# A change to a kernel

A Trainium2 kernel in raw Bass. Each change is traced through the code before it is run; then its result is given, and at the end why.

## The kernel

This version passes the check below. Parts that the changes do not touch are left out, as marked.

~~~python
from contextlib import ExitStack
import concourse.bass as bass
import concourse.mybir as mybir
# ... lines 4 to 9 stand in the diff
P = 128
HD = 64
NF = 128
HG = 4
NCHUNK = 16
UNIT = 4
TU = UNIT * P
EV = HD + 1
LN_EPS = 1e-5
EPS = 1e-6
def build(nc, x, Wq, Wk, Wv, Wo, W_feat, Wr1, br1, Wr2, br2, Ws1, bs1, Ws2, bs2, We1, be1, We2, be2, out):
    T, C = x.shape[1], x.shape[2]
    H = Wq.shape[1] // HD
    NG = H // HG
    GW = HG * HD
    NU = NCHUNK // UNIT
# ... lines 26 to 35 stand in the diff
        def sem(name):
            return ctx.enter_context(nc.semaphore(name))
        x_sb = sb("x_sb", [P, NCHUNK, C])
        xn = sb("xn", [P, NCHUNK, C])
        xT_hi = sb("xT_hi", [P, T], F32R)
        xT_lo = sb("xT_lo", [P, T], F32R)
        ident = sb("ident", [P, P])
# ... lines 43 to 46 left out
        w_raw = sb("w_raw", [P, 3, GW])
        w_hi = sb("w_hi", [P, 3, GW], F32R)
# ... lines 49 to 71 stand in the diff
        top = sb("top", [P, NCHUNK, 8])
        top_at = sb("top_at", [P, NCHUNK, 8], U32)
        top_e = sb("top_e", [P, NCHUNK, 2])
# ... lines 75 to 92 stand in the diff
        w_in = [sem("wq_in"), sem("wk_in"), sem("wv_in")]
        wo_in, wf_in = sem("wo_in"), sem("wf_in")
        r_in, b_in, e2_in, bd_in = sem("r_in"), sem("b_in"), sem("e2_in"), sem("bd_in")
        e1_in = [sem("e1_in0"), sem("e1_in1")]
        out_done = sem("out_done")
        consts_done = sem("consts_done")
        bd_zero = sem("bd_zero")
        half_done = sem("half_done")
        eps_done, rstd_done = sem("eps_done"), sem("rstd_done")
        r_split = sem("r_split")
        w_hi_done = [sem("wq_hi_done"), sem("wk_hi_done"), sem("wv_hi_done")]
        w_split = [sem("wq_split"), sem("wk_split"), sem("wv_split")]
        hi_done = sem("hi_done")
        e1_split = sem("e1_split")
# ... lines 107 to 111 left out
        w_done, wt_ready, wt_done = sem("w_done"), sem("wt_ready"), sem("wt_done")
        proj_ready, q_copied, q_squared = sem("proj_ready"), sem("q_copied"), sem("q_squared")
        feat_ready, phi_done = sem("feat_ready"), sem("phi_done")
        score_ready, masked = sem("score_ready"), sem("masked")
# ... lines 116 to 144 stand in the diff
                sp.dma_start(x_sb[:, u * UNIT:(u + 1) * UNIT, :], x_d[:, u * UNIT:(u + 1) * UNIT, :]).then_inc(x_in[u], 16)
            for j, (src, arrived) in enumerate(((Wq, w_in[0]), (Wk, w_in[1]), (Wv, w_in[2]))):
                sp.dma_start(w_raw[:, j, :], src[:, 0:GW]).then_inc(arrived, 16)
            sp.wait_ge(bd_zero, 1)
            sp.dma_start(wr1[:, 0:R], Wr1).then_inc(r_in, 16)
# ... lines 150 to 171 stand in the diff
            for u in range(NU):
                sp.wait_ge(res_done, u + 1)
                sp.dma_start(out_d[:, u * UNIT:(u + 1) * UNIT, :], x_sb[:, u * UNIT:(u + 1) * UNIT, :]).then_inc(out_done, 16)
            sp.wait_ge(out_done, 16 * NU)
        @block.gpsimd
        def _(pool):
            nc.gpsimd.memset(ident[:, :], 0.0).then_inc(consts_done, 1)
            nc.gpsimd.memset(minus_half[:, :], -0.5)
# ... lines 180 to 193 stand in the diff
            nc.gpsimd.tensor_tensor(rstd[:, :], rstd[:, :], minus_half[:, :], ALU.pow).then_inc(rstd_done, 1)
            splits = [0]
            def split(hi, lo, raw):
                nc.gpsimd.tensor_copy(hi, raw).then_inc(hi_done, 1)
                splits[0] += 1
# ... lines 199 to 211 stand in the diff
                nc.tensor.matmul(dst, l_hi, r_hi, start=start, stop=False)
                nc.tensor.matmul(dst, l_hi, r_lo, start=False, stop=False)
                return nc.tensor.matmul(dst, l_lo, r_hi, start=False, stop=stop)
            pe.wait_ge(consts_done, 2)
            for u in range(NU):
                pe.wait_ge(xn_done, u + 1)
                for c in range(UNIT):
                    last = nc.tensor.transpose(bank[u][:, c * P:(c + 1) * P], xn[:, u * UNIT + c, :], ident[:, :])
                last.then_inc(xt_ready, 1)
            pe.wait_ge(r_split, 1)
# ... lines 222 to 228 stand in the diff
                    pe.wait_ge(rh_done, n // UNIT + 1)
                last = nc.tensor.matmul(bank[0][:, n * E:(n + 1) * E],
# ... lines 231 to 237 stand in the diff
                if attends:
                    if c == 0:
                        pe.wait_ge(phi_done, n * 2 + 2 * UNIT)
                    for h in range(HG):
# ... lines 242 to 249 left out
                def feature(h):
                    j = n + FEAT_AHEAD
                    s = (i + FEAT_AHEAD) % 2
                    if h == 0:
                        pe.wait_ge(q_squared, j + 1)
                    if not isinstance(j, int) or j > 0:
# ... lines 256 to 262 stand in the diff
                if attends and i > 0:
                    pe.wait_ge(st_done, g * (NCHUNK - 1) + i)
# ... lines 265 to 271 stand in the diff
                        pe.wait_ge(xlo_done, NU)
                    if b == 0 and t0 == 0:
                        pe.wait_ge(w_split[0], g + (i + PROJ_AHEAD) // NCHUNK + 1)
# ... lines 275 to 281 left out
                if attends:
                    pe.wait_ge(masked, n + 1)
                    if c == 0:
                        pe.wait_ge(v_done, n + UNIT)
                    for h in range(HG):
# ... lines 287 to 293 stand in the diff
                    for h in range(HG):
                        last = nc.tensor.matmul(STATE[:, h * EV:(h + 1) * EV], k_tok[:, h, :], v1[:, u, c, h, :],
                                                start=True, stop=True)
                    if i == 0:
# ... lines 298 to 304 stand in the diff
                    if i > -FEAT_AHEAD:
                        pe.wait_ge(v_done, n + FEAT_AHEAD)
                    last = mm3(VY[:, 0:GW], xT_hi[:, j * P:(j + 1) * P], xT_lo[:, j * P:(j + 1) * P],
                               w_hi[:, 2, :], w_lo[:, 2, :])
# ... lines 309 to 315 left out
            def output(g, i, dst):
                pe.wait_ge(yt_done, g * NCHUNK + (i + 1))
                for p in range(2):
                    last = nc.tensor.matmul(dst[:, 384:384 + C], yT[:, p, :], wo[:, bass.ds(g * 2 + p, 1), :],
                                            start=(p == 0), stop=(p == 1))
# ... lines 321 to 367 stand in the diff
                act.wait_ge(xt_ready, u + 1)
                nc.scalar.copy(xT_hi[:, u * TU:(u + 1) * TU], bank[u][:, :]).then_inc(xhi_done, 1)
            for j in range(3):
                act.wait_ge(w_in[j], 16)
                nc.scalar.copy(w_hi[:, j, :], w_raw[:, j, :]).then_inc(w_hi_done[j], 1)
            act.wait_ge(r_in, 64)
            for u in range(NU):
# ... lines 375 to 381 stand in the diff
                    act.wait_ge(w_in[j], g * 16 + 32)
                    act.wait_ge(vy_ready if j == 2 else proj_ready, g * NCHUNK + slots)
                    nc.scalar.copy(w_hi[:, j, :], w_raw[:, j, :]).then_inc(w_hi_done[j], 1)
                if 0 <= i < NCHUNK - 1:
                    act.wait_ge(ktok_ready, g * (NCHUNK - 1) + (i + 1))
                    nc.scalar.copy(k_tok[:, :, :], KTOK[:, :]).then_inc(ktok_done, 1)
                def features(h):
# ... lines 389 to 402 stand in the diff
                        act.wait_ge(yt_ready, n + 1)
                    if i == -FEAT_AHEAD:
                        act.wait_ge(consts_done, 5)
                    nc.scalar.copy(v1[:, (i + FEAT_AHEAD) // UNIT % 2, i % UNIT, :, 0:HD],
                                   VY[:, 0:GW].rearrange("p (h d) -> p h d", d=HD)).then_inc(v_done, 1)
                if i >= 0:
                    act.wait_ge(yt_ready, n + 1)
                    nc.scalar.copy(yT[:, :, :], VY[:, GW:2 * GW]).then_inc(yt_done, 1)
            def after(g):
                pass
            def between(i):
                if i == 2:
                    act.wait_ge(lgs_done, 1)
                    nc.scalar.activation(gate[:, :, :], gate[:, :, :], ACT.Exp).then_inc(ex_done, 1)
# ... lines 417 to 436 stand in the diff
            def link(ins):
                chain[0] += 1
                ins.then_inc(dve, 1)
                vec.wait_ge(dve, chain[0])
# ... lines 441 to 463 left out
            for j in range(3):
                vec.wait_ge(w_hi_done[j], 1)
                nc.vector.tensor_tensor(w_lo[:, j, :], w_raw[:, j, :], w_hi[:, j, :].bitcast(F32),
# ... lines 467 to 473 stand in the diff
                    vec.wait_ge(w_hi_done[j], g + 2)
                    nc.vector.tensor_tensor(w_lo[:, j, :], w_raw[:, j, :], w_hi[:, j, :].bitcast(F32),
                                            ALU.subtract).then_inc(w_split[j], 1)
# ... lines 477 to 484 stand in the diff
                    nc.vector.tensor_copy(stack[HD:P, s, 1, :], PROJ[HD:P, :]).then_inc(q_copied, 1)
                if i >= 0:
                    vec.wait_ge(outp_ready, n + 1)
# ... lines 488 to 507 left out
            def after(g):
                vec.wait_ge(st_ready, g * (NCHUNK + 1) + (NCHUNK + 1))
                gather(NCHUNK - 1, OUT)
            def bc(a, k=E):
                return a.unsqueeze(2).to_broadcast([P, NCHUNK, k])
            def between(i):
                if i == 1:
                    vec.wait_ge(lg_done, 1)
                    link(nc.vector.tensor_reduce(row1[:, :], gate[:, :, :], AX.X, ALU.max))
                    nc.vector.tensor_tensor(gate[:, :, :], gate[:, :, :], bc(row1[:, :]), ALU.subtract).then_inc(lgs_done, 1)
                if i == 3:
                    vec.wait_ge(ex_done, 1)
                    link(nc.vector.tensor_reduce(row1[:, :], gate[:, :, :], AX.X, ALU.add))
                    link(nc.vector.reciprocal(row1[:, :], row1[:, :]))
                    link(nc.vector.tensor_tensor(gate[:, :, :], gate[:, :, :], bc(row1[:, :]), ALU.mult))
                    for n in range(NCHUNK):
                        last = nc.vector.max(top[:, n, :], gate[:, n, :])
                    link(last)
                    nc.vector.tensor_tensor(row2[:, :], top[:, :, 1], top[:, :, 0], ALU.subtract).then_inc(d_done, 1)
                if i == 4:
                    for n in range(NCHUNK):
                        last = nc.vector.max_index(top_at[:, n, :], top[:, n, :], gate[:, n, :])
                    link(last)
                    link(nc.vector.tensor_copy(top_e[:, :, :], top_at[:, :, 0:2]))
                if i == 6:
# ... lines 533 to 568 stand in the diff
def kernel(**inputs):
# ... lines 570 to 577 left out
        args.append(nc.dram_tensor(name, a.shape, mybir.dt.from_np(a.dtype), kind="ExternalInput").ap())
    shape = arrays['L0_attn_x'].shape
# ... lines 580 to 582 left out
~~~

## The check

Each version is built for the chip and then run in the instruction-level simulator with its race detector on. The run must end, and the outputs must be finite and agree with the reference within bounds. A version can fail by a data race, a semaphore race, a deadlock, NaN or inf, wrong values, a read of memory that it has not written, or a refusal by the build. The simulator fills memory that was never written with NaN and refuses most reads of bytes that still belong to an earlier tile.

## Change 1, to the kernel above

~~~diff
--- before.py
+++ after.py
@@ -4,6 +4,7 @@
 F32 = mybir.dt.float32
 F32R = mybir.dt.float32r
 U32 = mybir.dt.uint32
+I32 = mybir.dt.int32
 ALU = mybir.AluOpType
 ACT = mybir.ActivationFunctionType
 AX = mybir.AxisListType
@@ -26,10 +27,15 @@
     R = Wr1.shape[1]
     E, _, I = We1.shape
     IB = I // P
-    NX = E + 1
-    assert T == NCHUNK * P and C == P and W_feat.shape == (HD, NF)
+    TOP = 2
+    TILES = TOP * NCHUNK + E - 1
+    SHIFT = P.bit_length() - 1
+    RING = 3
+    assert TILES % RING == 0 and T == NCHUNK * P and C == P and W_feat.shape == (HD, NF)
     x_d = x.rearrange("a (n p) c -> p (a n) c", p=P)
     out_d = out.rearrange("a (n p) c -> p (a n) c", p=P)
+    x_slots = nc.dram_tensor("x_slots", (TILES * P, C), F32, kind="Internal").ap()
+    y_slots = nc.dram_tensor("y_slots", (TILES * P, C), F32, kind="Internal").ap()
     with ExitStack() as ctx:
         def sb(name, shape, dt=F32):
             return ctx.enter_context(nc.sbuf_tensor(name, shape, dt))
@@ -49,23 +55,35 @@
         w_lo = sb("w_lo", [P, 3, GW], F32R)
         wo = sb("wo", [P, H * HD // P, C])
         wf_q = sb("wf_q", [P, 2, NF])
-        stack = sb("stack", [P, 2, 2, TU])
-        phi = sb("phi", [P, 2, 2, HG, TU])
+        area = sb("area", [P, 5 * HG * TU])
+        phi = area[:, 0:4 * HG * TU].rearrange("p (u a h t) -> p u a h t", u=2, a=2, h=HG)
+        stack = area[:, 4 * HG * TU:].rearrange("p (s h t) -> p s h t", s=2, h=2)
+        hr = area[0:R + 1, 0:T]
+        x_tiles = area[:, 0:TILES * C].rearrange("p (n c) -> p n c", c=C)
+        y_tiles = area[:, TILES * C:2 * TILES * C].rearrange("p (n c) -> p n c", c=C)
+        hid = area[:, TILES * C:TILES * C + 2 * I * UNIT].rearrange("p (s b t) -> p s b t", s=2, b=IB)
         v1 = sb("v1", [P, 2, UNIT, HG, EV])
-        causal = sb("causal", [P, HG, P])
-        probs = sb("probs", [P, HG, P])
-        k_tok = sb("k_tok", [P, HG, NF])
-        state = sb("state", [P, 2, HG, EV])
+        causal = sb("causal", [P, P])
         den = sb("den", [P, HG])
-        y = sb("y", [P, HG, HD])
-        yT = sb("yT", [P, 2, P])
+        places, used = {}, 0
+        for name, size in (("probs", HG * P), ("k_tok", HG * NF), ("state", 2 * HG * EV), ("y", HG * HD), ("yT", 2 * P)):
+            places[name] = slice(used, used + size)
+            used += size
+        small = sb("small", [P, used])
+        probs = small[:, places["probs"]].rearrange("p (h q) -> p h q", h=HG)
+        k_tok = small[:, places["k_tok"]].rearrange("p (h f) -> p h f", h=HG)
+        state = small[:, places["state"]].rearrange("p (s h e) -> p s h e", s=2, h=HG)
+        y = small[:, places["y"]].rearrange("p (h d) -> p h d", h=HG)
+        yT = small[:, places["yT"]].rearrange("p (b t) -> p b t", b=2)
+        h_tile = small[:, 0:RING * I].rearrange("p (s i) -> p s i", s=RING)
+        hT_tile = small[:, RING * I:(RING + 1) * I].rearrange("p (b t) -> p b t", b=IB)
         s_sum = sb("s_sum", [P, NCHUNK, C])
         wr1 = sb("wr1", [P, P])
-        wr1_hi = sb("wr1_hi", [P, P], F32R)
-        wr1_lo = sb("wr1_lo", [P, P], F32R)
+        xg_hi = sb("xg_hi", [P, RING, P], F32R)
+        xg_lo = sb("xg_lo", [P, RING, P], F32R)
+        wr1_hi, wr1_lo = xg_hi[:, 0, :], xg_lo[:, 0, :]
         br1_c = sb("br1_c", [R, 1])
         wr2 = sb("wr2", [R + 1, E])
-        hr = sb("hr", [R + 1, T])
         gate = sb("gate", [P, NCHUNK, E])
         row1 = sb("row1", [P, NCHUNK])
         row2 = sb("row2", [P, NCHUNK])
@@ -75,18 +93,34 @@
         tp = sb("tp", [P, 2, NCHUNK])
         iota_e = sb("iota_e", [P, NCHUNK, E])
         wtok = sb("wtok", [P, NCHUNK, E])
+        chosen = sb("chosen", [P, TOP, NCHUNK, E])
         wtmp = sb("wtmp", [P, NCHUNK, E])
+        before = sb("before", [P, P])
+        ones = sb("ones", [P, P])
+        ranks = sb("ranks", [P, 2, NCHUNK, E])
+        upto = sb("upto", [P, NCHUNK, E])
+        count_i = sb("count_i", [P, E], I32)
+        tiles_of = sb("tiles_of", [P, E])
+        tile_end = sb("tile_end", [P, E])
+        slot_base = sb("slot_base", [P, E])
+        slot_f = sb("slot_f", [P, TOP, NCHUNK])
+        slot = sb("slot", [P, TOP, NCHUNK], U32)
+        iota_t = sb("iota_t", [P, TILES, E - 1])
+        expert_f = sb("expert_f", [P, TILES])
+        expert = sb("expert", [P, TILES], I32)
         wtokT = sb("wtokT", [P, P])
         be2_bd = sb("be2_bd", [P, NCHUNK, C])
         bs2_b = sb("bs2_b", [P, C])
         e1_raw = sb("e1_raw", [P, 2, I])
-        e1_hi = sb("e1_hi", [P, NX, I], F32R)
-        e1_lo = sb("e1_lo", [P, NX, I], F32R)
-        e1_rows = sb("e1_rows", [P, P])
-        e1_b = sb("e1_b", [P, NX, IB])
-        e2 = sb("e2", [P, NX, IB, C])
-        hid = [phi[:, k // 2, k % 2, :, :] for k in range(3)]
+        e1_hi = sb("e1_hi", [P, E + 1, I], F32R)
+        e1_lo = sb("e1_lo", [P, E + 1, I], F32R)
+        s1_rows = sb("s1_rows", [P, P])
+        s1_b = sb("s1_b", [P, IB])
+        e1_b = sb("e1_b", [P, E, I])
+        e2 = sb("e2", [P, E + 1, IB, C])
         acc = xn
+        x_ring = e1_raw[:, 0, 0:RING * C].rearrange("p (s c) -> p s c", c=C)
+        got = e1_raw[:, :, :].rearrange("p a (b k c) -> p (a b) k c", b=2, k=TOP)
         bank = [ctx.enter_context(nc.psum_tensor(f"bank{i}", [P, 512], F32)) for i in range(8)]
         PROJ, VY, FEAT, SCORE, KTOK, OUT, STATE = bank[0], bank[1], bank[2:4], bank[4], bank[5], bank[6], bank[7]
         x_in = [sem(f"x_in{i}") for i in range(NU)]
@@ -116,29 +150,57 @@
         ktok_ready, ktok_done = sem("ktok_ready"), sem("ktok_done")
         outp_ready, y_done = sem("outp_ready"), sem("y_done")
         vy_ready, v_done, yt_ready, yt_done = sem("vy_ready"), sem("v_done"), sem("yt_ready"), sem("yt_done")
-        den_done, m_done, lgs_done = sem("den_done"), sem("m_done"), sem("lgs_done")
+        den_done, lgs_done = sem("den_done"), sem("lgs_done")
         st_ready, st_done, s_added = sem("st_ready"), sem("st_done"), sem("s_added")
+        chosen_done, rank_ready, rank_done, slots_done = sem("chosen_done"), sem("rank_ready"), sem("rank_done"), sem("slots_done")
+        experts_done, scattered, zeroed = sem("experts_done"), sem("scattered"), sem("zeroed")
+        xg_in = [sem(f"xg_in{i}") for i in range(RING)]
         h_ready, h_done = sem("h_ready"), sem("h_done")
         o_ready, o_done = sem("o_ready"), sem("o_done")
-        g_done, res_done = sem("g_done"), sem("res_done")
+        t_placed, t_ready, t_hi, t_lo = sem("t_placed"), sem("t_ready"), sem("t_hi"), sem("t_lo")
+        l1_ready, l1_biased, l1_done = sem("l1_ready"), sem("l1_biased"), sem("l1_done")
+        ht_ready, ht_done = sem("ht_ready"), sem("ht_done")
+        l2_ready, l2_done = sem("l2_ready"), sem("l2_done")
+        stored, gathered, combined = sem("stored"), [sem(f"gathered{i}") for i in range(4)], sem("combined")
+        g_done, m_done, res_done = sem("g_done"), sem("m_done"), sem("res_done")
         block = ctx.enter_context(nc.Block())
-        LAST = NG * NCHUNK
         FEAT_AHEAD, PROJ_AHEAD = 4, 5
-        def over_groups(eng, step, after, between=None):
-            for n in range(-PROJ_AHEAD, 0):
-                step(0, n)
-            with eng.Fori(0, NG - 1) as g:
+        def group_0(step, after, between):
+            for i in range(-PROJ_AHEAD, NCHUNK):
+                step(0, i, NCHUNK)
+                if i >= 0:
+                    between(i)
+            after(0)
+        def other_groups(eng, step, after, between):
+            end = NG * NCHUNK
+            for i in range(-PROJ_AHEAD, 0):
+                step(1, i, end)
+            with eng.Fori(1, NG - 1) as g:
                 for i in range(NCHUNK):
-                    step(g, i)
+                    step(g, i, end)
                 after(g)
             for i in range(NCHUNK):
-                step(NG - 1, i)
-                if between is not None:
-                    between(i)
+                step(NG - 1, i, end)
+                between(i)
             after(NG - 1)
-        def ahead(g, i, by):
-            return i + by >= 0 and not (isinstance(g, int) and g * NCHUNK + i + by >= LAST)
+        def ahead(g, i, by, end):
+            return i + by >= 0 and not (isinstance(g, int) and g * NCHUNK + i + by >= end)
+        def nothing(i):
+            pass
+        L1_AHEAD, X_AHEAD = 2, 3
+        def over_tiles(eng, turn):
+            for s in range(-X_AHEAD, 0):
+                turn(s, s % RING)
+            with eng.Fori(0, TILES // RING - 1) as r:
+                for k in range(RING):
+                    turn(r * RING + k, k)
+            for k in range(RING):
+                turn(TILES - RING + k, k)
+        def within(s, by):
+            return not isinstance(s, int) or 0 <= s + by < TILES
         RESPLIT = {9: (0, 14), 11: (1, 16), 12: (2, 16)}
+        GATE_STEP = 12
+        ZERO_DMAS = -(-TILES // NCHUNK)
         @block.sync
         def _(sp):
             for u in range(NU):
@@ -150,22 +212,36 @@
             sp.dma_start(br1_c[:, :], br1.rearrange("(r a) -> r a", a=1)).then_inc(r_in, 16)
             sp.dma_start(wr2[0:R, :], Wr2).then_inc(r_in, 16)
             sp.dma_start(wr2[R:R + 1, :], br2.rearrange("(a e) -> a e", a=1)).then_inc(r_in, 16)
-            sp.dma_start(e1_rows[0:IB, :], bs1.rearrange("(b p) -> b p", p=P)).then_inc(b_in, 16)
-            sp.dma_start(e1_rows[IB:NX * IB, :], be1.rearrange("e (b p) -> (e b) p", p=P)).then_inc(b_in, 16)
             sp.dma_start(wf_q[0:HD, 0, :], W_feat).then_inc(wf_in, 16)
             sp.dma_start(wf_q[HD:P, 1, :], W_feat).then_inc(wf_in, 16)
             sp.dma_start(wo[:, :, :], Wo.rearrange("(b p) c -> p b c", p=P)).then_inc(wo_in, 16)
-            for e in range(NX):
+            for j, src in enumerate((Wq, Wk, Wv)):
+                sp.wait_ge(w_split[j], 1)
+                sp.dma_start(w_raw[:, j, :], src[:, GW:2 * GW]).then_inc(w_in[j], 16)
+            sp.wait_ge(bd_zero, 2)
+            slots_by_row = x_slots.rearrange("(p n) c -> p n c", p=P)
+            for n in range(0, TILES, NCHUNK):
+                w = min(NCHUNK, TILES - n)
+                sp.dma_start(slots_by_row[:, n:n + w, :], be2_bd[:, 0:w, :]).then_inc(zeroed, 16)
+            for e in range(E + 1):
                 if e >= 2:
                     sp.wait_ge(e1_split, e - 1)
-                sp.dma_start(e1_raw[:, e % 2, :], Ws1 if e == 0 else We1[e - 1]).then_inc(e1_in[e % 2], 16)
+                sp.dma_start(e1_raw[:, e % 2, :], Ws1 if e == E else We1[e]).then_inc(e1_in[e % 2], 16)
+            sp.dma_start(s1_rows[0:IB, :], bs1.rearrange("(b p) -> b p", p=P)).then_inc(b_in, 16)
             sp.dma_start(bs2_b[:, :], bs2.rearrange("(a c) -> a c", a=1).broadcast_to([P, C])).then_inc(b_in, 16)
-            sp.dma_start(e2[:, 0, :, :], Ws2.rearrange("(b p) c -> p b c", p=P)).then_inc(e2_in, 16)
-            sp.dma_start(e2[:, 1:NX, :, :], We2.rearrange("e (b p) c -> p e b c", p=P)).then_inc(e2_in, 16)
-            sp.wait_ge(bd_zero, 2)
+            sp.dma_start(e1_b[:, :, :], be1.rearrange("(a e) i -> a e i", a=1).broadcast_to([P, E, I])).then_inc(b_in, 16)
+            sp.dma_start(e2[:, 0:E, :, :], We2.rearrange("e (b p) c -> p e b c", p=P)).then_inc(e2_in, 16)
+            sp.dma_start(e2[:, E, :, :], Ws2.rearrange("(b p) c -> p b c", p=P)).then_inc(e2_in, 16)
+            sp.wait_ge(zeroed, 16 * ZERO_DMAS)
             for n in range(NCHUNK):
                 sp.dma_start(be2_bd[n * E:(n + 1) * E, n, :], be2).then_inc(bd_in, 16)
-            with sp.Fori(0, NG - 1) as g:
+            sp.wait_ge(scattered, 16 * TOP * NCHUNK)
+            sp.wait_ge(s_added, NCHUNK)
+            per = TILES // RING
+            for m in range(RING):
+                sp.dma_start(x_tiles[:, m * per:(m + 1) * per, :],
+                             x_slots[m * per * P:(m + 1) * per * P, :].rearrange("(n p) c -> p n c", p=P)).then_inc(xg_in[m], 16)
+            with sp.Fori(1, NG - 1) as g:
                 for j, src in enumerate((Wq, Wk, Wv)):
                     sp.wait_ge(w_split[j], g + 1)
                     sp.dma_start(w_raw[:, j, :], src[:, bass.ds((g + 1) * GW, GW)]).then_inc(w_in[j], 16)
@@ -180,14 +256,20 @@
             pool.wait_ge(consts_done, 1)
             nc.gpsimd.affine_select(out=ident[:, :], in_=ident[:, :], compare_op=ALU.not_equal, fill=1.0, base=0,
                                     pattern=[[-1, P]], channel_multiplier=1).then_inc(consts_done, 1)
-            nc.gpsimd.memset(e1_rows[:, :], 0.0)
+            nc.gpsimd.memset(s1_rows[:, :], 0.0)
             nc.gpsimd.memset(wr1[:, :], 0.0).then_inc(bd_zero, 1)
+            nc.gpsimd.memset(ones[:, :], 1.0)
+            nc.gpsimd.memset(before[:, :], 1.0)
+            nc.gpsimd.iota(iota_t[:, :, :], pattern=[[1, TILES], [0, E - 1]], base=0, channel_multiplier=0,
+                           allow_small_or_imprecise_dtypes=True)
             nc.gpsimd.iota(iota_e[:, :, :], pattern=[[0, NCHUNK], [1, E]], base=0, channel_multiplier=0,
                            allow_small_or_imprecise_dtypes=True)
-            nc.gpsimd.memset(causal[:, :, :], 1.0).then_inc(consts_done, 1)
+            nc.gpsimd.memset(causal[:, :], 1.0).then_inc(consts_done, 1)
             pool.wait_ge(consts_done, 3)
-            nc.gpsimd.affine_select(out=causal[:, :, :], in_=causal[:, :, :], compare_op=ALU.is_ge, fill=0.0, base=0,
-                                    pattern=[[0, HG], [1, P]], channel_multiplier=-1).then_inc(consts_done, 1)
+            nc.gpsimd.affine_select(out=causal[:, :], in_=causal[:, :], compare_op=ALU.is_ge, fill=0.0, base=0,
+                                    pattern=[[1, P]], channel_multiplier=-1)
+            nc.gpsimd.affine_select(out=before[:, :], in_=before[:, :], compare_op=ALU.is_gt, fill=0.0, base=0,
+                                    pattern=[[1, P]], channel_multiplier=-1).then_inc(consts_done, 1)
             pool.wait_ge(var_done, 1)
             nc.gpsimd.tensor_scalar(rstd[:, :], mean_var[:, :, 1], LN_EPS, None, ALU.add).then_inc(eps_done, 1)
             pool.wait_ge(eps_done, 1)
@@ -199,13 +281,31 @@
                 pool.wait_ge(hi_done, splits[0])
                 return nc.gpsimd.tensor_tensor(lo, raw, hi.bitcast(F32), ALU.subtract)
             pool.wait_ge(r_in, 64)
-            split(wr1_hi[:, :], wr1_lo[:, :], wr1[:, :]).then_inc(r_split, 1)
+            split(wr1_hi, wr1_lo, wr1[:, :]).then_inc(r_split, 1)
             nc.gpsimd.memset(v1[:, :, :, :, :], 1.0).then_inc(consts_done, 1)
             nc.gpsimd.memset(s_sum[:, :, :], 0.0).then_inc(consts_done, 1)
             nc.gpsimd.memset(be2_bd[:, :, :], 0.0).then_inc(bd_zero, 1)
-            for e in range(NX):
+            for e in range(E + 1):
                 pool.wait_ge(e1_in[e % 2], 16 * (e // 2 + 1))
                 split(e1_hi[:, e, :], e1_lo[:, e, :], e1_raw[:, e % 2, :]).then_inc(e1_split, 1)
+            pool.wait_ge(slots_done, 1)
+            pool.wait_ge(zeroed, 16 * ZERO_DMAS)
+            for n in range(NCHUNK):
+                for k in range(TOP):
+                    nc.gpsimd.indirect_dma_start(x_slots, bass.IndirectOffsetOnAxis(ap=slot[:, k, n:n + 1], axis=0),
+                                                 xn[:, n, :], None).then_inc(scattered, 16)
+            by_tile = y_slots.rearrange("(n p) c -> p n c", p=P)
+            with pool.Fori(0, TILES // RING) as r:
+                pool.wait_ge(l2_done, r * RING + RING)
+                at = bass.ds(r * RING, RING)
+                nc.gpsimd.dma_start(by_tile[:, at, :], y_tiles[:, at, :]).then_inc(stored, 16)
+            pool.wait_ge(stored, 16 * (TILES // RING))
+            for n in range(NCHUNK):
+                if n >= 4:
+                    pool.wait_ge(combined, n - 3)
+                for k in range(TOP):
+                    nc.gpsimd.indirect_dma_start(got[:, n % 4, k, :], None, y_slots,
+                                                 bass.IndirectOffsetOnAxis(ap=slot[:, k, n:n + 1], axis=0)).then_inc(gathered[n % 4], 16)
         @block.tensor
         def _(pe):
             def mm3(dst, l_hi, l_lo, r_hi, r_lo, start=True, stop=True):
@@ -222,7 +322,7 @@
             pe.wait_ge(half_done, 1)
             for u in range(NU):
                 pe.wait_ge(xlo_done, u + 1)
-                mm3(bank[4 + u][:, :], wr1_hi[:, :], wr1_lo[:, :], xT_hi[:, u * TU:(u + 1) * TU],
+                mm3(bank[4 + u][:, :], wr1_hi, wr1_lo, xT_hi[:, u * TU:(u + 1) * TU],
                     xT_lo[:, u * TU:(u + 1) * TU]).then_inc(rh_ready, 1)
             for n in range(NCHUNK):
                 if n % UNIT == 0:
@@ -231,7 +331,7 @@
                                         hr[:, n * P:(n + 1) * P], wr2[:, :], start=True, stop=True)
             last.then_inc(lg_ready, 1)
             pe.wait_ge(lg_done, 1)
-            def step(g, i):
+            def step(g, i, end):
                 n = g * NCHUNK + i
                 u, c = (i // UNIT) % 2, i % UNIT
                 attends = i >= 0
@@ -256,7 +356,7 @@
                         pe.wait_ge(phi_done, j * 2 + (h - 1))
                     nc.tensor.matmul(FEAT[h][:, :], wf_q[:, h, :], stack[:, s, h, :],
                                      start=True, stop=True).then_inc(feat_ready, 1)
-                if ahead(g, i, FEAT_AHEAD):
+                if ahead(g, i, FEAT_AHEAD, end):
                     if i == -FEAT_AHEAD:
                         pe.wait_ge(wf_in, 32)
                     feature(0)
@@ -265,7 +365,7 @@
                     for h in range(HG):
                         nc.tensor.matmul(OUT[:, h * EV:(h + 1) * EV], phi[:, u, 0, h, c * P:(c + 1) * P],
                                          state[:, i % 2, h, :], start=(h == 0), stop=False, skip_group_check=True)
-                if ahead(g, i, PROJ_AHEAD):
+                if ahead(g, i, PROJ_AHEAD, end):
                     b = (i + PROJ_AHEAD) % UNIT
                     t0 = (i + PROJ_AHEAD) % NCHUNK // UNIT * TU
                     if i == -PROJ_AHEAD:
@@ -287,7 +387,7 @@
                         last = nc.tensor.matmul(OUT[:, h * EV:(h + 1) * EV], probs[:, h, :], v1[:, u, c, h, :],
                                                 start=(i == 0 and h == 0), stop=True, skip_group_check=True)
                     last.then_inc(outp_ready, 1)
-                if ahead(g, i, FEAT_AHEAD):
+                if ahead(g, i, FEAT_AHEAD, end):
                     feature(1)
                 if attends and i < NCHUNK - 1:
                     pe.wait_ge(ktok_done, g * (NCHUNK - 1) + (i + 1))
@@ -298,7 +398,7 @@
                         last.then_inc(st_ready, 1)
                 if attends and i > 0:
                     output(g, i - 1, STATE)
-                if ahead(g, i, FEAT_AHEAD):
+                if ahead(g, i, FEAT_AHEAD, end):
                     j = (i + FEAT_AHEAD) % NCHUNK
                     if j == 0:
                         pe.wait_ge(w_split[2], g + (i + FEAT_AHEAD) // NCHUNK + 1)
@@ -321,47 +421,75 @@
                 last.then_inc(st_ready, 1)
             def after(g):
                 output(g, NCHUNK - 1, OUT)
+            def between(i):
+                if i == 9:
+                    pe.wait_ge(chosen_done, 1)
+                    nc.tensor.matmul(KTOK[:, 0:P], before[:, :], wtmp[:, :, :], start=True, stop=True)
+                    nc.tensor.matmul(KTOK[:, P:2 * P], ones[:, :], wtmp[:, :, :], start=True,
+                                     stop=True).then_inc(rank_ready, 1)
+                    pe.wait_ge(rank_done, 1)
             pe.wait_ge(wo_in, 16)
-            over_groups(pe, step, after)
+            group_0(step, after, between)
+            pe.wait_ge(s_added, NCHUNK)
             pe.wait_ge(w_done, 1)
             pe.wait_ge(b_in, 48)
             nc.tensor.transpose(bank[0][:, 0:P], wtok[:, :, :], ident[:, :])
-            nc.tensor.transpose(bank[0][:, P:2 * P], e1_rows[:, :], ident[:, :]).then_inc(wt_ready, 1)
+            nc.tensor.transpose(bank[0][:, P:2 * P], s1_rows[:, :], ident[:, :]).then_inc(wt_ready, 1)
             pe.wait_ge(wt_done, 1)
-            pe.wait_ge(e1_split, NX)
+            pe.wait_ge(e1_split, E + 1)
             pe.wait_ge(e2_in, 32)
             pe.wait_ge(bd_in, 16 * NCHUNK)
-            with pe.Fori(0, NU) as u:
-                tokens = bass.ds(u * TU, TU)
-                def first(e):
+            def shared_first(u):
+                for b in range(IB):
+                    if u > 0:
+                        pe.wait_ge(h_done, (u - 1) * IB + b + 1)
+                    cols = slice(b * P, (b + 1) * P)
+                    t = slice(u * TU, (u + 1) * TU)
+                    mm3(bank[b][:, :], e1_hi[:, E, cols], e1_lo[:, E, cols], xT_hi[:, t], xT_lo[:, t]).then_inc(h_ready, 1)
+            shared_first(0)
+            for u in range(NU):
+                if u + 1 < NU:
+                    shared_first(u + 1)
+                pe.wait_ge(h_done, (u + 1) * IB)
+                if u >= 2:
+                    pe.wait_ge(o_done, u - 1)
+                dst = bank[4 + u % 2]
+                nc.tensor.matmul(dst[:, :], wtokT[:, :], be2_bd[:, u * UNIT:(u + 1) * UNIT, :], start=True,
+                                 stop=False, skip_group_check=True)
+                for c in range(UNIT):
                     for b in range(IB):
-                        if e > 0:
-                            pe.wait_ge(h_done, u * (NX * IB) + ((e - 1) * IB + b + 1))
-                        cols = slice(b * P, (b + 1) * P)
-                        mm3(bank[b][:, :], e1_hi[:, e, cols], e1_lo[:, e, cols], xT_hi[:, tokens],
-                            xT_lo[:, tokens]).then_inc(h_ready, 1)
-                def second(e):
-                    pe.wait_ge(h_done, u * (NX * IB) + (e + 1) * IB)
-                    if e in (1, 2):
-                        pe.wait_ge(o_done, u * NX + 1)
-                    elif e > 2:
-                        pe.wait_ge(o_done, u * NX + (e - 2))
-                    dst = bank[4 + e % 3]
-                    if e == 0:
-                        nc.tensor.matmul(dst[:, :], wtokT[:, :], be2_bd[:, bass.ds(u * UNIT, UNIT), :],
-                                         start=True, stop=False, skip_group_check=True)
-                    for c in range(UNIT):
-                        for b in range(IB):
-                            last = nc.tensor.matmul(dst[:, c * P:(c + 1) * P], hid[e % 3][:, b, c * P:(c + 1) * P],
-                                                    e2[:, e, b, :], start=(e > 0 and b == 0), stop=(b == IB - 1),
-                                                    skip_group_check=True)
-                    last.then_inc(o_ready, 1)
-                first(0)
-                for e in range(1, NX):
-                    first(e)
-                    second(e - 1)
-                second(NX - 1)
-                pe.wait_ge(o_done, u * NX + (NX - 1))
+                        last = nc.tensor.matmul(dst[:, c * P:(c + 1) * P], hid[:, u % 2, b, c * P:(c + 1) * P],
+                                                e2[:, E, b, :], start=False, stop=(b == IB - 1), skip_group_check=True)
+                last.then_inc(o_ready, 1)
+            pe.wait_ge(o_done, NU)
+            pe.wait_ge(experts_done, 1)
+            def turn(s, k):
+                if within(s, 0):
+                    pe.wait_ge(l1_done, s + 1)
+                    for b in range(IB):
+                        last = nc.tensor.transpose(bank[4][:, b * P:(b + 1) * P], h_tile[:, k, b * P:(b + 1) * P], ident[:, :])
+                    last.then_inc(ht_ready, 1)
+                if within(s, L1_AHEAD):
+                    kk = (k + L1_AHEAD) % RING
+                    of = nc.tensor.value_load(expert[0:1, bass.ds(s + L1_AHEAD, 1)], min_val=0, max_val=E - 1)
+                    pe.wait_ge(t_lo, s + (L1_AHEAD + 1))
+                    mm3(bank[kk][:, :], xg_hi[:, kk, :], xg_lo[:, kk, :], e1_hi[:, bass.ds(of, 1), :],
+                        e1_lo[:, bass.ds(of, 1), :]).then_inc(l1_ready, 1)
+                if within(s, X_AHEAD):
+                    if isinstance(s, int) and -X_AHEAD < s < 0:
+                        pe.wait_ge(t_lo, s + X_AHEAD)
+                    pe.wait_ge(t_placed, s + (X_AHEAD + 1))
+                    nc.tensor.transpose(bank[3][:, 0:P], x_ring[:, k, :], ident[:, :]).then_inc(t_ready, 1)
+                if within(s, 0):
+                    of = nc.tensor.value_load(expert[0:1, bass.ds(s, 1)], min_val=0, max_val=E - 1)
+                    pe.wait_ge(ht_done, s + 1)
+                    for b in range(IB):
+                        last = nc.tensor.matmul(bank[5 + k][:, 0:C], hT_tile[:, b, :], e2[:, bass.ds(of, 1), b, :],
+                                                start=(b == 0), stop=(b == IB - 1))
+                    last.then_inc(l2_ready, 1)
+            over_tiles(pe, turn)
+            pe.wait_ge(l2_done, TILES)
+            other_groups(pe, step, after, nothing)
         @block.scalar
         def _(act):
             for u in range(NU):
@@ -375,7 +503,7 @@
                 act.wait_ge(rh_ready, u + 1)
                 nc.scalar.activation(hr[0:R, u * TU:(u + 1) * TU], bank[4 + u][0:R, :], ACT.Relu,
                                      bias=br1_c[:, :]).then_inc(rh_done, 1)
-            def step(g, i):
+            def step(g, i, end):
                 n = g * NCHUNK + i
                 if i in RESPLIT and not isinstance(g, int):
                     j, slots = RESPLIT[i]
@@ -389,14 +517,14 @@
                     b, u = i % UNIT, (i + FEAT_AHEAD) // UNIT % 2
                     act.wait_ge(feat_ready, n * 2 + (2 * FEAT_AHEAD + h + 1))
                     nc.scalar.activation(phi[:, u, b // 2, b % 2 * 2 + h, :], FEAT[h][:, :], ACT.Exp).then_inc(phi_done, 1)
-                if ahead(g, i, FEAT_AHEAD):
+                if ahead(g, i, FEAT_AHEAD, end):
                     features(0)
-                if ahead(g, i, PROJ_AHEAD):
+                if ahead(g, i, PROJ_AHEAD, end):
                     s = (i + PROJ_AHEAD) % 2
                     act.wait_ge(q_copied, n + PROJ_AHEAD + 1)
                     nc.scalar.activation(stack[HD:P, s, 0, :], stack[0:HD, s, 0, :], ACT.Square)
                     nc.scalar.activation(stack[0:HD, s, 1, :], stack[HD:P, s, 1, :], ACT.Square).then_inc(q_squared, 1)
-                if ahead(g, i, FEAT_AHEAD):
+                if ahead(g, i, FEAT_AHEAD, end):
                     features(1)
                     act.wait_ge(vy_ready, n + FEAT_AHEAD + 1)
                     if i >= 0:
@@ -417,20 +545,38 @@
                 if i == 5:
                     act.wait_ge(d_done, 1)
                     nc.scalar.activation(row2[:, :], row2[:, :], ACT.Exp, scale=0.5).then_inc(e2x_done, 1)
-            over_groups(act, step, after, between)
+            group_0(step, after, between)
+            act.wait_ge(proj_ready, NCHUNK)
+            act.wait_ge(vy_ready, NCHUNK)
+            for j in range(3):
+                act.wait_ge(w_in[j], 32)
+                nc.scalar.copy(w_hi[:, j, :], w_raw[:, j, :]).then_inc(w_hi_done[j], 1)
             act.wait_ge(wt_ready, 1)
             nc.scalar.copy(wtokT[:, :], bank[0][:, 0:P])
-            nc.scalar.copy(e1_b[:, :, :], bank[0][:, P:P + NX * IB]).then_inc(wt_done, 1)
+            nc.scalar.copy(s1_b[:, :], bank[0][:, P:P + IB]).then_inc(wt_done, 1)
             act.wait_ge(wt_done, 1)
-            with act.Fori(0, NU) as u:
-                for e in range(NX):
-                    for b in range(IB):
-                        act.wait_ge(h_ready, u * (NX * IB) + (e * IB + b + 1))
-                        nc.scalar.activation(hid[e % 3][:, b, :], bank[b][:, :], ACT.Silu,
-                                             bias=e1_b[:, e, b:b + 1]).then_inc(h_done, 1)
-                act.wait_ge(o_done, u * NX + NX)
-                part = acc[:, bass.ds(u * UNIT, UNIT), :]
-                nc.scalar.activation(part, part, ACT.Silu).then_inc(g_done, 1)
+            for u in range(NU):
+                for b in range(IB):
+                    act.wait_ge(h_ready, u * IB + b + 1)
+                    nc.scalar.activation(hid[:, u % 2, b, :], bank[b][:, :], ACT.Silu,
+                                         bias=s1_b[:, b:b + 1]).then_inc(h_done, 1)
+            def turn(s, k):
+                if within(s, 0):
+                    act.wait_ge(ht_ready, s + 1)
+                    nc.scalar.copy(hT_tile[:, :, :], bank[4][:, :]).then_inc(ht_done, 1)
+                if within(s, L1_AHEAD):
+                    kk = (k + L1_AHEAD) % RING
+                    act.wait_ge(l1_biased, s + (L1_AHEAD + 1))
+                    nc.scalar.activation(h_tile[:, kk, :], h_tile[:, kk, :], ACT.Silu).then_inc(l1_done, 1)
+                if within(s, X_AHEAD):
+                    act.wait_ge(t_ready, s + (X_AHEAD + 1))
+                    nc.scalar.copy(xg_hi[:, k, :], bank[3][:, 0:P]).then_inc(t_hi, 1)
+            over_tiles(act, turn)
+            def gate_steps(i):
+                if i == GATE_STEP:
+                    act.wait_ge(combined, NCHUNK)
+                    nc.scalar.activation(acc[:, :, :], acc[:, :, :], ACT.Silu).then_inc(g_done, 1)
+            other_groups(act, step, after, gate_steps)
         @block.vector
         def _(vec):
             chain = [0]
@@ -467,7 +613,7 @@
                                         ALU.subtract).then_inc(w_split[j], 1)
             vec.wait_ge(lg_ready, 1)
             nc.vector.tensor_copy(gate[:, :, :], bank[0][:, 0:NCHUNK * E]).then_inc(lg_done, 1)
-            def step(g, i):
+            def step(g, i, end):
                 n = g * NCHUNK + i
                 if i in RESPLIT and not isinstance(g, int):
                     j = RESPLIT[i][0]
@@ -477,8 +623,8 @@
                 if i >= 0:
                     vec.wait_ge(score_ready, n + 1)
                     nc.vector.tensor_tensor(probs[:, :, :], SCORE[:, :].rearrange("p (h q) -> p h q", q=P),
-                                            causal[:, :, :], ALU.mult).then_inc(masked, 1)
-                if ahead(g, i, PROJ_AHEAD):
+                                            causal[:, :].unsqueeze(1).to_broadcast([P, HG, P]), ALU.mult).then_inc(masked, 1)
+                if ahead(g, i, PROJ_AHEAD, end):
                     s = (i + PROJ_AHEAD) % 2
                     vec.wait_ge(proj_ready, n + PROJ_AHEAD + 1)
                     nc.vector.tensor_copy(stack[0:HD, s, 0, :], PROJ[0:HD, :])
@@ -533,36 +679,95 @@
                     vec.wait_ge(e2x_done, 1)
                     link(nc.vector.tensor_scalar(row1[:, :], row2[:, :], 1.0, None, ALU.add))
                     link(nc.vector.reciprocal(tp[:, 0, :], row1[:, :]))
-                    link(nc.vector.tensor_tensor(tp[:, 1, :], tp[:, 0, :], row2[:, :], ALU.mult))
-                    link(nc.vector.tensor_tensor(wtok[:, :, :], iota_e[:, :, :], bc(top_e[:, :, 0]), ALU.is_equal))
-                    link(nc.vector.tensor_tensor(wtok[:, :, :], wtok[:, :, :], bc(tp[:, 0, :]), ALU.mult))
-                    link(nc.vector.tensor_tensor(wtmp[:, :, :], iota_e[:, :, :], bc(top_e[:, :, 1]), ALU.is_equal))
-                    link(nc.vector.tensor_tensor(wtmp[:, :, :], wtmp[:, :, :], bc(tp[:, 1, :]), ALU.mult))
-                    nc.vector.tensor_tensor(wtok[:, :, :], wtok[:, :, :], wtmp[:, :, :], ALU.add).then_inc(w_done, 1)
+                    nc.vector.tensor_tensor(tp[:, 1, :], tp[:, 0, :], row2[:, :], ALU.mult)
+                    for k in range(TOP):
+                        last = nc.vector.tensor_tensor(chosen[:, k, :, :], iota_e[:, :, :], bc(top_e[:, :, k]), ALU.is_equal)
+                    link(last)
+                    nc.vector.tensor_tensor(wtmp[:, :, :], chosen[:, 0, :, :], chosen[:, 1, :, :], ALU.add).then_inc(chosen_done, 1)
+                if i == 9:
+                    vec.wait_ge(rank_ready, 1)
+                    nc.vector.tensor_copy(ranks[:, :, :, :], KTOK[:, 0:2 * P]).then_inc(rank_done, 1)
+                    vec.wait_ge(rank_done, 1)
+                    for e in range(E):
+                        last = nc.vector.tensor_tensor_scan(upto[:, :, e], ones[:, 0:NCHUNK], ranks[:, 1, :, e], 0.0,
+                                                            ALU.mult, ALU.add)
+                    link(last)
+                    link(nc.vector.tensor_scalar(count_i[:, :], upto[:, NCHUNK - 1, :], float(P - 1), None, ALU.add))
+                    link(nc.vector.tensor_scalar(count_i[:, :], count_i[:, :], SHIFT, None, ALU.arith_shift_right))
+                    link(nc.vector.tensor_copy(tiles_of[:, :], count_i[:, :]))
+                    link(nc.vector.tensor_tensor_scan(tile_end[:, :], ones[:, 0:E], tiles_of[:, :], 0.0, ALU.mult, ALU.add))
+                    link(nc.vector.tensor_tensor(slot_base[:, :], tile_end[:, :], tiles_of[:, :], ALU.subtract))
+                    link(nc.vector.tensor_scalar(slot_base[:, :], slot_base[:, :], float(P), None, ALU.mult))
+                    link(nc.vector.tensor_tensor(upto[:, :, :], upto[:, :, :], ranks[:, 1, :, :], ALU.subtract))
+                    link(nc.vector.tensor_tensor(upto[:, :, :], upto[:, :, :], ranks[:, 0, :, :], ALU.add))
+                    link(nc.vector.tensor_tensor(upto[:, :, :], upto[:, :, :],
+                                                 slot_base[:, :].unsqueeze(1).to_broadcast([P, NCHUNK, E]), ALU.add))
+                    for k in range(TOP):
+                        link(nc.vector.tensor_tensor(wtmp[:, :, :], upto[:, :, :], chosen[:, k, :, :], ALU.mult))
+                        link(nc.vector.tensor_reduce(slot_f[:, k, :], wtmp[:, :, :], AX.X, ALU.add))
+                    nc.vector.tensor_copy(slot[:, :, :], slot_f[:, :, :]).then_inc(slots_done, 1)
+                if i == 10:
+                    link(nc.vector.tensor_tensor(iota_t[:, :, :], iota_t[:, :, :],
+                                                 tile_end[:, 0:E - 1].unsqueeze(1).to_broadcast([P, TILES, E - 1]), ALU.is_ge))
+                    link(nc.vector.tensor_reduce(expert_f[:, :], iota_t[:, :, :], AX.X, ALU.add))
+                    nc.vector.tensor_copy(expert[:, :], expert_f[:, :]).then_inc(experts_done, 1)
+                    for k in range(TOP):
+                        last = nc.vector.tensor_tensor(chosen[:, k, :, :], chosen[:, k, :, :], bc(tp[:, k, :]), ALU.mult)
+                    link(last)
+                    nc.vector.tensor_tensor(wtok[:, :, :], chosen[:, 0, :, :], chosen[:, 1, :, :], ALU.add).then_inc(w_done, 1)
             vec.wait_ge(consts_done, 6)
-            over_groups(vec, step, after, between)
+            group_0(step, after, between)
+            for j in range(3):
+                vec.wait_ge(w_hi_done[j], 2)
+                nc.vector.tensor_tensor(w_lo[:, j, :], w_raw[:, j, :], w_hi[:, j, :].bitcast(F32),
+                                        ALU.subtract).then_inc(w_split[j], 1)
             vec.wait_ge(b_in, 48)
-            vec.wait_ge(w_done, 1)
-            with vec.Fori(0, NU) as u:
-                part = bass.ds(u * UNIT, UNIT)
-                for e in range(NX):
-                    vec.wait_ge(o_ready, u * NX + (e + 1))
-                    src = bank[4 + e % 3]
-                    if e == 0:
-                        nc.vector.tensor_tensor(acc[:, part, :], src[:, :].rearrange("p (n c) -> p n c", c=C),
-                                                bs2_b[:, :].unsqueeze(1).to_broadcast([P, UNIT, C]),
-                                                ALU.add).then_inc(o_done, 1)
-                    else:
-                        vec.wait_ge(o_done, u * NX + e)
-                        for c in range(UNIT):
-                            at = bass.ds(u * UNIT + c, 1)
-                            last = nc.vector.scalar_tensor_tensor(acc[:, at, :], src[:, c * P:(c + 1) * P],
-                                                                  wtok[:, at, e - 1], acc[:, at, :], ALU.mult, ALU.add)
-                        last.then_inc(o_done, 1)
-                vec.wait_ge(g_done, u + 1)
+            vec.wait_ge(scattered, 16 * TOP * NCHUNK)
+            for u in range(NU):
+                vec.wait_ge(o_ready, u + 1)
+                nc.vector.tensor_tensor(acc[:, u * UNIT:(u + 1) * UNIT, :],
+                                        bank[4 + u % 2][:, :].rearrange("p (n c) -> p n c", c=C),
+                                        bs2_b[:, :].unsqueeze(1).to_broadcast([P, UNIT, C]), ALU.add).then_inc(o_done, 1)
+            vec.wait_ge(experts_done, 1)
+            for m in range(RING):
+                vec.wait_ge(xg_in[m], 16)
+            def turn(s, k):
+                if within(s, X_AHEAD):
+                    nc.vector.tensor_copy(x_ring[:, k, :], x_tiles[:, bass.ds(s + X_AHEAD, 1), :]).then_inc(t_placed, 1)
+                if within(s, L1_AHEAD):
+                    kk = (k + L1_AHEAD) % RING
+                    of = nc.vector.value_load(expert[0:1, bass.ds(s + L1_AHEAD, 1)], min_val=0, max_val=E - 1)
+                    vec.wait_ge(l1_ready, s + (L1_AHEAD + 1))
+                    nc.vector.tensor_tensor(h_tile[:, kk, :], bank[kk][:, :], e1_b[:, bass.ds(of, 1), :], ALU.add).then_inc(l1_biased, 1)
+                if within(s, X_AHEAD):
+                    vec.wait_ge(t_hi, s + (X_AHEAD + 1))
+                    nc.vector.tensor_tensor(xg_lo[:, k, :], bank[3][:, 0:P], xg_hi[:, k, :].bitcast(F32),
+                                            ALU.subtract).then_inc(t_lo, 1)
+                if within(s, 0):
+                    vec.wait_ge(l2_ready, s + 1)
+                    nc.vector.tensor_copy(y_tiles[:, bass.ds(s, 1), :], bank[5 + k][:, 0:C]).then_inc(l2_done, 1)
+            over_tiles(vec, turn)
+            def finish(u):
+                part = slice(u * UNIT, (u + 1) * UNIT)
                 nc.vector.tensor_tensor(s_sum[:, part, :], s_sum[:, part, :], acc[:, part, :], ALU.mult).then_inc(m_done, 1)
                 vec.wait_ge(m_done, u + 1)
                 nc.vector.tensor_tensor(x_sb[:, part, :], x_sb[:, part, :], s_sum[:, part, :], ALU.add).then_inc(res_done, 1)
+            def combine(i):
+                if 1 <= i < 9:
+                    for n in (2 * i - 2, 2 * i - 1):
+                        vec.wait_ge(gathered[n % 4], 16 * TOP * (n // 4 + 1))
+                        link(nc.vector.scalar_tensor_tensor(acc[:, n, :], got[:, n % 4, 0, :], tp[:, 0, n:n + 1],
+                                                            acc[:, n, :], ALU.mult, ALU.add))
+                        nc.vector.scalar_tensor_tensor(acc[:, n, :], got[:, n % 4, 1, :], tp[:, 1, n:n + 1],
+                                                       acc[:, n, :], ALU.mult, ALU.add).then_inc(combined, 1)
+                if i > GATE_STEP:
+                    if i == GATE_STEP + 1:
+                        vec.wait_ge(g_done, 1)
+                    finish(i - GATE_STEP - 1)
+            vec.wait_ge(stored, 16 * (TILES // RING))
+            other_groups(vec, step, after, combine)
+            vec.wait_ge(s_added, NG * NCHUNK)
+            finish(NU - 1)
 NAMES = ['L0_attn_x', 'L0_attn_Wq', 'L0_attn_Wk', 'L0_attn_Wv', 'L0_attn_Wo', 'L0_attn_W_feat',
          'L0_ffn_Wr1', 'L0_ffn_br1', 'L0_ffn_Wr2', 'L0_ffn_br2', 'L0_ffn_Ws1', 'L0_ffn_bs1', 'L0_ffn_Ws2',
          'L0_ffn_bs2', 'L0_ffn_We1', 'L0_ffn_be1', 'L0_ffn_We2', 'L0_ffn_be2']
~~~

### Trace

1. Diff in order.
- `area` now holds `phi`, `stack`, `hr`, `x_tiles`, `y_tiles`, `hid`. `small` holds `probs`, `k_tok`, `state`, `y`, `yT`, `h_tile`, `hT_tile`. `xg_hi/xg_lo` slot 0 is also `wr1_hi/lo`. `e1_raw` is also `x_ring` and `got`. New routing tensors, DRAM `x_slots`, `y_slots`, new semaphores.
- Driver: group 0, shared expert, tile loop, then the other groups.
- SP: early reload of `w_raw`, zero fill of `x_slots`, changed biases, tile loads.
- Pool: `ones`, `before`, `iota_t`; scatter, store, gather.
- PE: rank matmuls in KTOK, shared expert, tile turns on banks 0-7.
- ACT and DVE: matching turns, slot arithmetic, `combine`, `finish`.

2. `area`. From the indexing, E = 8 (NCHUNK*E fills P) and IB = 4 (banks 0-3), so I = 512. TILES = 32+7 = 39, divisible by 3. `area` has 10240 floats: `phi` 0-8191, `stack` 8192-10239, `x_tiles` 0-4991, `y_tiles` 4992-9983, `hid` 4992-9087. Does a tile load hit live `phi`? SP does `sp.wait_ge(s_added, NCHUNK)`, and the chunk 15 output follows every phi read of group 0. ACT writes `hid` behind `h_ready`, which PE raises after the same wait. `hr` is read by the router matmuls before PE issues any feature matmul, so `phi` is later. DVE writes `y_tiles` behind `l2_ready`, after PE's last `hid` read. Group 1 rewrites `stack` only after DVE's `vec.wait_ge(stored, ...)`, and ACT depends on `q_copied`.

3. `small`: 512+512+520+256+256 = 2056; `h_tile` 0-1535, `hT_tile` 1536-2047. It is first written after PE's `s_added` wait, and group 1 starts on PE after `l2_done` 39. The ones columns are in `v1`, which is not aliased.

4. Space. With H = 16 the large tensors are 10240+2048+2048+4096+2304+1024+256+2080+2056+2048+9216+4096+4608+2048+1024 = 49192 floats. The small printed ones add 3760, and the four omitted lines about 160. That is about 53112 floats, 212,448 bytes, against about 208 KiB. H is not printed and decides `wo`, so the total cannot be fixed. It is tight, with no overrun shown.

5. Constants. Pool increments `consts_done` at ident, select, causal memset, the `before` select, `v1`, `s_sum`: 6 in all, as DVE awaits. `before` is read after DVE's `chosen_done`, itself after 6. Its pattern keeps q-p > 0, so column q counts earlier tokens.

6. Weight reload. SP loads group 1 after `w_split[j]` 1, making `w_in[j]` 32. ACT waits `proj_ready` 16, `vy_ready` 16 and `w_in` 32; `w_hi_done` becomes 2, `w_split` 2. PE at (1,-5) needs `1+0+1` = 2. The loop at g=1 loads group 2: `w_in` 48, and ACT waits 16+32 = 48; DVE waits `w_hi_done` 3. Counts agree. Projection at g=1, i=-5 has n=11, and `q_copied` wait 17 is its first increment.

7. Zero fill: n = 0, 16, 32 gives 3 DMAs, and `ZERO_DMAS` = 3. The source `be2_bd` is zero after `bd_zero` 2, and it is rewritten only after `zeroed` 48. Pool also waits 48 before scattering. `b_in` is three DMAs, 48; `e2_in` two, 32.

8. Ranks. Does PE's pause at `rank_done` close a cycle? PE issues all of step 9 before `between(9)`, so DVE can finish its step 9. `chosen_done` comes at 6. KTOK was freed by `ktok_done` in step 9, and its next write follows `rank_done`. Two `start=True` matmuls clear bits, not data, by the Trainium skill's PSUM page; neither accumulates later, so both halves survive.

9. Slots. The scan gives inclusive chunk totals; subtracting totals and adding the rank gives the place inside the expert. (count+127)>>7 tiles, base = 128*(end-tiles). The sum of ceilings of 4096 rows is at most 39 tiles, so the greatest slot is 4991. Tile t's expert is the number of the first 7 ends not above t: 0 to 7. Dependent DVE operations are linked; the one after `tp[:, 1]` is independent and `link(last)` follows.

10. Scatter reads `xn`, and DVE overwrites it as `acc` only after `scattered` 512. All rows have unique slots, so no two scatters name one row. Unused slots hold zero, hence no NaN there.

11. Shared expert. u=0,1,2,3 use banks 4,5,4,5; u=2 waits `o_done` 1. ACT's `hid` slot 0 for u=2 needs `h_ready` 9, issued after the second matmuls of u=0. `be2_bd` with weighted `wtokT` supplies the output bias.

12. Tile turns. s=-3: DVE places tile 0, PE transposes to bank 3, ACT copies hi, DVE subtracts, `t_lo` 1. s=-2: PE waits `t_lo` 1, runs tile 0 in bank 0, then transposes tile 1. s=-1 likewise. s=0: `l1_done` 1, transposes into bank 4, tile 2 in bank 2, tile 3 in bank 3, `ht_done` 1, bank 5. Can bank 0 be overwritten by tile 3 at s=1 before DVE read tile 0? `l1_done` 1 at s=0 already covers it. `h_tile` slot 0 is rewritten behind `l1_ready` 4, issued after tile 0's transposes.

13. Banks 5-7. Tile s+3 reuses the bank of tile s: PE waits `t_placed` s+5 at turn s+1, and DVE raises it after its copy of tile s. At the end, tile 38 reuses bank 7 from tile 35: PE waits `l1_done` 39, which needs DVE's turn 36, after copy 35. No cycle appears: DVE's waits at turn s need only PE and ACT work enabled by turn s-1 or by its own earlier `t_placed` and `l1_biased`.

14. `x_ring` over `e1_raw`: PE waited `e1_split` 9 before the `o_ready` that DVE awaited, so the Pool splits are done. `got` is written after `stored` 208 (13 DMAs), hence after all tiles. n=4 waits `combined` 1, freeing slot 0; n=15 waits 12. Each `gathered[n%4]` gains 32 per round, matching the waits.

15. `expert` loads follow `experts_done` on both engines. Dynamic operands are `[P,1,512]` moving, one bank out; the DVE reads one PSUM input plus SBUF. All legal.

16. End. Combine runs at i=1..8, ACT's Silu at 12 waits `combined` 16, `finish` 0,1,2 at 13,14,15. At i=15 unit 2 needs chunks 8-11, whose last add precedes `masked` of step 15, which PE awaited before `outp_ready`. Unit 3 waits `s_added` NG*16.

17. Weighing: no fault is established. The riskiest new access is DVE's write of `acc` over `xn`, closed by `vec.wait_ge(scattered, 16 * TOP * NCHUNK)`. Residual doubt is the space total and dynamic register use. The forecast is a pass.

Verdict before the run: it passes the check (chance of passing: 73 in 100).

### Result

The version passed the check.

## Why change 1 passed

A near version failed with a data race:

~~~text
RaceCondition: Single-core race (core 0)
WRITE(area) without proper synchronization with prior op READ(area) that updates stored to 144, but this WRITE only waited on stored >= 0. The prior op is SDMA packets on SWDGE queue 0 (qPoolDynamic) engines 0,1,2,3,4,5,6,7,8,9,10,11,12,13,14,15 (#40 on engine 0).
[cut]
~~~

From that version to this one:

~~~diff
--- before.py
+++ after.py
@@ -765,4 +765,5 @@
                         vec.wait_ge(g_done, 1)
                     finish(i - GATE_STEP - 1)
+            vec.wait_ge(stored, 16 * (TILES // RING))
             other_groups(vec, step, after, combine)
             vec.wait_ge(s_added, NG * NCHUNK)
~~~

`area` holds data with different lifetimes. `y_tiles` takes floats 4992 to 9983, and `stack` takes 8192 to 10239. The Pool-queue stores read `y_tiles` after DVE has filled it, and group 1 begins by writing `stack` from DVE.

`l2_done` shows only that DVE filled a tile, not that a store has read it. The line that holds is `vec.wait_ge(stored, 16 * (TILES // RING))`, 13 stores or 208, placed just before `other_groups(vec, step, after, combine)`.

The near version lacks only this line. Its message names a WRITE to `area` that waited on `stored >= 0`, against a READ that brings `stored` to 144. That is the ninth store: tiles 24 to 26, floats 8064 to 8447. It is the first store to reach `stack`. The write is likely DVE's first copy into `stack[0:HD, s, 0, :]` with s = 0, floats 8192 to 8703.

The same wait covers `phi` indirectly: ACT's group 1 writes need `feat_ready`, which needs `q_squared`, and that needs `q_copied` from DVE.

The deciding rule is the checker's, from the message: a compute engine's write over bytes that a DMA reads must be ordered after that DMA, here by a wait for its semaphore. The Trainium skill's DMA page agrees that only the full count of 16 per DMA means completion. The chip was not run.

The trace in hindsight. The forecast was right. Step 2 decided it: it set `y_tiles` at 4992-9983 against `stack` at 8192-10239 and closed the overlap with the `stored` wait on DVE and the `q_copied` dependence of ACT. Step 14 gave the count, 13 stores or 208.

One detail is wrong, without effect on the forecast: step 15 gives the dynamic moving operands as `[P,1,512]`, which holds for `e1_hi` and `e1_lo`, but `e2[:, bass.ds(of, 1), b, :]` is `[P,1,128]`. Step 17 named `acc` over `xn` as the riskiest access, while the near run shows a failure at `stack`, which step 2 had covered.

The pass settles the space total that step 4 left open, and for the simulator the dynamic register use that step 17 doubted. Steps 2 and 3 rest partly on the left-out `s_added` increment, and step 16 on the left-out additions to `s_sum`. The choice H = 16 in step 4 was a guess.

To carry over. When one buffer is shared between a DMA source and a later phase's working storage, check that every engine that rewrites it is ordered after the DMA, directly or through another engine, for example by a wait for the full count of the DMA's own semaphore, not just by the semaphore that shows the source was filled.
